# A change to a kernel

A Trainium2 kernel in raw Bass. Each change is traced through the code before it is run; then its result is given, and at the end why.

## The inputs

From the reference program:

~~~python
kernel_name = 'mk_xattn_ffn_d1_seqx_r4_0a30d2'
~~~

The reference program's inputs, by name, type and shape:

~~~text
x: float32 [128, 128, 256]
ctx_1024: float32 [128, 128, 256]
L0_xattn_wq: float32 [256, 256]
L0_xattn_wk: float32 [256, 256]
L0_xattn_wv: float32 [256, 256]
L0_xattn_wo: float32 [256, 256]
L0_ffn_W_in: float32 [256, 1024]
L0_ffn_b_in: float32 [1024]
L0_ffn_W_out: float32 [1024, 256]
L0_ffn_b_out: float32 [256]
~~~

## The kernel

This version passes the check below. Parts that the changes do not touch are left out, as marked.

~~~python
from contextlib import ExitStack
import concourse.bass as bass
from concourse import mybir
ALU = mybir.AluOpType
ACT = mybir.ActivationFunctionType
F32 = mybir.dt.float32
F16 = mybir.dt.float16
I16 = mybir.dt.int16
I32 = mybir.dt.int32
U32 = mybir.dt.uint32
AX_X = mybir.AxisListType.X
AX_XY = mybir.AxisListType.XY
RMAX = bass.bass_isa.ReduceOp.max
P = 128
HD = 16
NH = P // HD
NF = P // 2
KTOP = 4
UNROLL = 8
PEELED = 8
LAST = 5
INT16 = 32767.0
INT8 = 127.0
TINY = 1e-8
EPS = 1e-5
SAVED = 4
FINISH_AT = 4
OUT_AFTER = (4, 5, 6, 7)
C_DFT = 0
C_INV = C_DFT + P
C_ID = C_INV
C_MASK = C_ID + P
C_IOTA = C_MASK + P
C_LOW = C_IOTA + HD
C_KEEP = C_LOW + 1
C_ALL = C_KEEP + 3
W_UP = 64.0
Q_DOWN = 2.0 ** -22
G_UP = P / 2.0
CORR_UP = W_UP * W_UP * Q_DOWN * G_UP
def constants():
# ... lines 42 to 60 left out
    table[:, C_ID:C_ID + P] = np.eye(P)
    table[:, C_MASK:C_MASK + P] = (t[:, None] % NH) == (t[None, :] % NH)
    table[:, C_IOTA:C_IOTA + HD] = np.arange(HD)
    table[:, C_LOW] = t // NH + P
# ... lines 65 to 69 left out
def xattn_ffn_kernel(nc, x, ctx_in, ctx_turned, wq, wk, wv, wo, w_in, b_in, w_out, b_out, table, inv_table, out, x1_dram, h_dram):
    B, L, D = x.shape
    FF = w_in.shape[0]
    DC = D // P
    FC = FF // P
    PAIRS = B // 2
    QUADS = B // 4
    assert L == P and DC == 2 and (PAIRS - PEELED) % UNROLL == 0 and QUADS % 2 == 0
    x_v = x.rearrange("(n b) l d -> n l b d", b=2)
    c_v = ctx_in.rearrange("(n b) l d -> n l b d", b=2)
# ... lines 80 to 82 left out
    with ExitStack() as ctx:
        def sb(name, shape, dt):
            return ctx.enter_context(nc.sbuf_tensor(name, shape, dt))
        def sem(name):
            return ctx.enter_context(nc.semaphore(name))
# ... lines 88 to 97 left out
        win16 = sb("win16", [P, DC, FF], F16)
        wout16 = sb("wout16", [P, FC, D], F16)
        xnt = sb("xnt", [P, PAIRS, DC, 2, P], F32)
        xq = xnt[:, :, :, :, :].bitcast(F16).rearrange("p n c b l -> p (n c b l)").rearrange(
            "p (q s c t) -> p q s c t", q=QUADS, s=2, c=DC)
        b_in_sb = sb("b_in_sb", [P, FC], F32)
        b_out_sb = sb("b_out_sb", [P, D], F32)
        xmax = sb("xmax", [P, PAIRS], F32)
        hmax = sb("hmax", [P, QUADS, FC], F32)
        win_max = sb("win_max", [P, FC], F32)
        win_up = sb("win_up", [P, FC], F32)
        wout_max = sb("wout_max", [P, FC], F32)
        wout_up = sb("wout_up", [P, FC], F32)
        wout_rel = sb("wout_rel", [P, FC], F32)
        z_scale = sb("z_scale", [P, FC], F32)
        one = sb("one", [P, 12], F32)
        x_amax, x_up, h_amax, h_up, y_scale, wo_top, wo_topr, wo_part, xm_part, hm_part = [
            one[:, n:n + 1] for n in range(10)]
        ARENA = 14700
        arena = sb("arena", [P, ARENA], F32)
        at = [0]
        def cut(n, words, shape):
            a = at[0]
            at[0] += n * words
            assert at[0] <= ARENA
            return [arena[:, a + k * words:a + (k + 1) * words].rearrange(shape[0], **shape[1]) for k in range(n)]
        PAIR = ("p (b d) -> p b d", dict(b=2))
        FOUR = ("p (c b l) -> p c b l", dict(c=2, b=2))
# ... lines 126 to 131 left out
        HALVES = ("p (s k) -> p s k", dict(s=2))
# ... lines 133 to 142 left out
        SMALL = ("p (g k) -> p g k", dict(g=4))
# ... lines 144 to 163 left out
        half = cut(1, 2, ("p (b d) -> p b d", dict(b=2)))[0]
        raw = xnt[:, :, :, :, :].rearrange("p n c b l -> p (n c b l)")[:, PAIRS * 512 - 10240:PAIRS * 512]
        w_in_raw = raw[:, 0:2048].rearrange("p (c d) -> p c d", c=FC)
        w_out_raw = raw[:, 2048:4096].rearrange("p (c n) -> p c n", c=FC)
        w_in_i = raw[:, 4096:5120].bitcast(I16).rearrange("p (c d) -> p c d", c=FC)
        w_out_i = raw[:, 5120:6144].bitcast(I16).rearrange("p (c d) -> p c d", c=FC)
        w_in_qt = raw[:, 6144:8192].rearrange("p (c d) -> p c d", c=FC)
        w_attn_raw = raw[:, 8192:10240].rearrange("p (w c n) -> p w c n", w=4, c=DC)
# ... lines 172 to 179 left out
        bank = [ctx.enter_context(nc.psum_tensor(f"bank{n}", [P, 512], F32)) for n in range(8)]
        four = lambda n: bank[n][:, :].rearrange("p (c b l) -> p c b l", c=2, b=2)
        freq = lambda n: bank[n][:, :].rearrange("p (c r b f) -> p c r b f", c=2, r=2, b=2)
        pair = lambda n: bank[n][:, :].rearrange("p (b d) -> p b d", b=2)
        names = """const_in direct_in weights_in w_in_loaded ffn_in w_in_rounded w_in_back w_in_ready
            half_ready p1 p2 rstd1 rstd2 ln1 ln1_stats ln2_stats front_cf front_fx
            cf_out fx_out v_done k_done q_done vt_out q_out q_patched terms_done sums_done inv_done
            sc_top hd_done top_done shift_done exp_done w16_done wrep_done mt_done mt_out ot_done
            ot_out ot_low fx_low cf_low sum_high cs_ready ct_high ct_ready w_high w_split y_done x1_done xn1_done xnt_done xnt_out xmax_part x_chain w_chain ln_chain
            wo_chain sc_chain xmax_all xmax_done x_scale wtop_all xi_done xhi_done xlo_done b_mm
            b_gelu b_max hmax_part hmax_all h_scale c_mm c_gelu c_hq c_hi c_lo c_y c_x1b
            c_out""".split()
        S = {n: sem("s_" + n) for n in names}
        s_x_in = [sem(f"s_x_in{n}") for n in range(UNROLL)]
        s_t_in = sem("s_t_in")
        s_c_in = [sem(f"s_c_in{n}") for n in range(2)]
        s_x1_st = sem("s_x1_st")
        s_x1_ld = [sem(f"s_x1_ld{n}") for n in range(2)]
        s_h_st = [sem(f"s_h_st{n}") for n in range(2)]
        s_h_ld = sem("s_h_ld")
        s_out = [sem(f"s_out{n}") for n in range(2)]
        def wait(eng, s, n):
            if isinstance(n, int) and n <= 0:
                return
            eng.wait_ge(s, n)
        def upto(n):
            return min(n, PAIRS) if isinstance(n, int) else n
        s_passed = sem("s_passed")
        def wait_apart(eng, s, n):
            eng.wait_ge(s, n)
            if not isinstance(n, int):
                eng.sem_inc(s_passed, 1)
        def steps(eng, step, last=LAST):
            for t in range(PEELED):
                step(t, t % UNROLL)
            with eng.Fori(PEELED // UNROLL, PAIRS // UNROLL) as j:
                for k in range(UNROLL):
                    step(j * UNROLL + k, k)
            for t in range(PAIRS, PAIRS + last):
                step(t, t % UNROLL)
        def active(t, lagged):
            if isinstance(t, int):
                return 0 <= t - lagged < PAIRS
            return True
        def landed(t, n):
            return 16 * (t // 2 + 1) if isinstance(t, int) else (t - n % 2) * 8 + 16
        NEW = FC - SAVED
        block = ctx.enter_context(nc.Block())
        @block.sync
        def _(sp):
            sp.dma_start(w_in_raw, w_in.rearrange("(c p) d -> p c d", p=P)).then_inc(S["w_in_loaded"], 16)
            sp.dma_start(cst[:, :], table).then_inc(S["const_in"], 16)
            sp.dma_start(w_out_raw, w_out.rearrange("(c p) n -> p c n", p=P)).then_inc(S["ffn_in"], 16)
            def rows(v, p):
                if isinstance(p, int):
                    return v[p]
                names = "abcde"[:len(v.shape) - 1]
                return v[(bass.ds(p, 1),) + (slice(None),) * (len(v.shape) - 1)].rearrange(
                    f"n {' '.join(names)} -> (n {names[0]}) {' '.join(names[1:])}")
            def load_x(t, n):
                wait(sp, S["x1_done"], t - (UNROLL - 1))
                sp.dma_start(xin[n], rows(x_v, t)).then_inc(s_x_in[n], 16)
            def load_context(t, n):
                wait(sp, S["front_cf"], t - 1)
                sp.dma_start(cin[n % 2], rows(c_v, t)).then_inc(s_c_in[n % 2], 16)
            def load_turned(p):
                wait(sp, S["ct_ready"], p)
                sp.dma_start(cturn, rows(ctx_turned, p)).then_inc(s_t_in, 16)
            load_x(0, 0)
            load_context(0, 0)
            for n, w in enumerate((wq, wv, wo, wk)):
                sp.dma_start(w_attn_raw[:, n, :, :], w.rearrange("(c p) n -> p c n", p=P)).then_inc(S["weights_in"], 16)
            sp.dma_start(inv16[:, :, :, :], inv_table).then_inc(S["direct_in"], 16)
            load_x(1, 1)
            load_context(1, 1)
            sp.dma_start(b_in_sb[:, :], b_in.rearrange("(c p) -> p c", p=P), allow_slow_non_contiguous=True).then_inc(S["ffn_in"], 16)
            sp.dma_start(b_out_sb[:, :], b_out.rearrange("(a n) -> a n", a=1).broadcast_to([P, D])).then_inc(S["ffn_in"], 16)
            def step(t, n):
                if active(t, 0) and not (isinstance(t, int) and t < 2):
                    load_x(t, n)
                if active(t, 1) and not (isinstance(t, int) and t < 3):
                    load_context(t - 1, n - 1)
                if active(t, LAST + 1):
                    p = t - (LAST + 1)
                    wait(sp, S["x1_done"], p + 1)
                    sp.dma_start(rows(x1_v, p), x1).then_inc(s_x1_st, 16)
                if active(t, 2):
                    load_turned(t - 2)
            steps(sp, step, LAST + 1)
            sp.wait_ge(s_x1_st, 16 * PAIRS)
            def store_hidden(q, m):
                sp.wait_ge(S["b_gelu"], q * FC + (FC + SAVED))
                sp.dma_start(rows(h_dram, q), halls[m][:, 0:SAVED, :].rearrange("p f t -> p (f t)")).then_inc(s_h_st[m], 16)
            with sp.Fori(0, QUADS // 2) as i:
                for m in range(2):
                    store_hidden(i * 2 + m, m)
            for m in range(2):
                sp.wait_ge(s_h_st[m], 16 * (QUADS // 2))
            def load_hidden(q):
                wait(sp, S["c_hq"], (q - 1) * FC + SAVED)
                sp.dma_start(hidden_in.rearrange("p f t -> p (f t)"), rows(h_dram, q)).then_inc(s_h_ld, 16)
            def load_x1(q, m):
                wait(sp, s_out[m], 16 * ((q - m) // 2) if isinstance(q, int) else (q - m) * 8)
                sp.dma_start(yq[:, m, :, :], rows(x1_q, q)).then_inc(s_x1_ld[m], 16)
            def store(q, m):
                wait(sp, S["c_out"], (q + 1) * 4)
                sp.dma_start(rows(out_q, q), yq[:, m, :, :]).then_inc(s_out[m], 16)
            sp.wait_ge(S["xlo_done"], QUADS)
            load_hidden(0)
            load_x1(0, 0)
            load_x1(1, 1)
            load_hidden(1)
            with sp.Fori(0, QUADS // 2 - 1) as i:
                for m in range(2):
                    load_hidden(i * 2 + (m + 2))
                    store(i * 2 + m, m)
                    load_x1(i * 2 + (m + 2), m)
            store(QUADS - 2, 0)
            store(QUADS - 1, 1)
            for m in range(2):
                sp.wait_ge(s_out[m], 16 * (QUADS // 2))
        @block.tensor
        def _(pe):
            pe.wait_ge(S["const_in"], 16)
# ... lines 304 to 311 left out
            PARTS = ((0, 0), (1, 0), (0, 1))
            def dft_context(p, n):
                m = n % 2
                wait(pe, s_c_in[m], landed(p, n))
                wait(pe, S["cf_low"], p)
                for c in range(DC):
                    for b in range(2):
                        last = nc.tensor.matmul(freq(1)[:, c, :, b, :], cin[m][:, b, c * P:(c + 1) * P], dft, start=True, stop=True)
                last.then_inc(S["front_cf"], 1)
            def dft_norm(p, n):
                m = n % 2
                wait(pe, S["ln1"], p + 1)
                wait(pe, S["fx_low"], p)
                for c in range(DC):
                    for b in range(2):
                        last = nc.tensor.matmul(freq(2)[:, c, :, b, :], xn[:, b, c * P:(c + 1) * P], dft, start=True, stop=True)
                last.then_inc(S["front_fx"], 1)
            def project_k(p):
                wait(pe, S["cf_low"], p + 1)
                wait(pe, S["terms_done"], p)
                for r in range(2):
                    for c in range(DC):
                        for n, (i, j) in enumerate(PARTS):
                            last = nc.tensor.matmul(bank[3][:, r * D:(r + 1) * D], cf16[:, i, c, r, :], w16[:, j, 3, c, :],
                                                    start=c == 0 and n == 0, stop=c == DC - 1 and n == 2)
                last.then_inc(S["k_done"], 1)
            def project_q(p):
                wait(pe, S["fx_low"], p + 1)
                wait(pe, S["q_patched"], p)
                for r in range(2):
                    for c in range(DC):
                        for n, (i, j) in enumerate(PARTS):
                            last = nc.tensor.matmul(bank[4][:, r * D:(r + 1) * D], fx16[:, i, c, r, :], w16[:, j, 0, c, :],
                                                    start=c == 0 and n == 0, stop=c == DC - 1 and n == 2)
                last.then_inc(S["q_done"], 1)
            def project_v(p, n):
                wait(pe, S["ct_ready"], p + 1)
                wait(pe, S["vt_out"], p)
                for e in range(DC):
                    for c in range(DC):
                        for k, (i, j) in enumerate(PARTS):
                            last = nc.tensor.matmul(bank[6][:, e * D:(e + 1) * D], w16[:, j, 1, c, e * P:(e + 1) * P],
                                                    ct16[:, i, c, :], start=c == 0 and k == 0, stop=c == DC - 1 and k == 2)
                last.then_inc(S["v_done"], 1)
            def mixing(p):
                wait(pe, S["wrep_done"], p + 1)
                wait(pe, S["x1_done"], p)
                for c in range(DC):
                    for b in range(2):
                        last = nc.tensor.transpose(four(0)[:, c, b, :], wrep[:, 2 * c + b, :, :].rearrange("p r h -> p (r h)"), ident)
                last.then_inc(S["mt_done"], 1)
            def turn_ln2(p, n):
                wait(pe, S["xn1_done"], p + 1)
                wait(pe, S["ot_out"], upto(p + 2))
                for c in range(DC):
                    for b in range(2):
                        last = nc.tensor.transpose(four(7)[:, c, b, :], xn1[:, b, c * P:(c + 1) * P], ident)
                last.then_inc(S["xnt_done"], 1)
            def attend(p, n):
                wait(pe, S["mt_out"], p + 1)
                wait(pe, S["vt_out"], p + 1)
                wait(pe, S["xnt_out"], p - 1)
                for c in range(DC):
                    for b in range(2):
                        last = nc.tensor.matmul(four(7)[:, c, b, :], vt[n % 2][:, c, b, :], mt[:, c, b, :], start=True, stop=True)
                last.then_inc(S["ot_done"], 1)
            def project_out(p):
                wait(pe, S["ot_low"], p + 1)
                wait(pe, S["mt_out"], p + 1)
                for b in range(2):
                    for c in range(DC):
                        for n, (i, j) in enumerate(PARTS):
                            last = nc.tensor.matmul(pair(0)[:, b, :], ot16[:, i, c, b, :], w16[:, j, 2, c, :],
                                                    start=c == 0 and n == 0, stop=c == DC - 1 and n == 2)
                last.then_inc(S["y_done"], 1)
            def inverse(p):
                wait(pe, S["cs_ready"], p + 1)
                wait(pe, S["top_done"], p)
                for e in range(DC):
                    for k in range(2):
                        for n, (i, j) in enumerate(PARTS):
                            last = nc.tensor.matmul(bank[5][:, e * D:(e + 1) * D], cs16[:, i, k, e * P:(e + 1) * P],
                                                    inv16[:, j, k, :], start=k == 0 and n == 0, stop=k == 1 and n == 2)
                last.then_inc(S["inv_done"], 1)
            def step(t, n):
                if active(t, 1):
                    dft_context(t - 1, n - 1)
                if active(t, 5):
                    project_out(t - 5)
                if active(t, 1):
                    dft_norm(t - 1, n - 1)
                if active(t, 3):
                    project_v(t - 3, n - 3)
                if active(t, 4):
                    mixing(t - 4)
                if active(t, 1):
                    project_q(t - 1)
                if active(t, 4):
                    attend(t - 4, n - 4)
                if active(t, 2):
                    inverse(t - 2)
                if active(t, 1):
                    project_k(t - 1)
                if active(t, 5):
                    turn_ln2(t - 5, n - 5)
            steps(pe, step)
            pe.wait_ge(S["top_done"], PAIRS)
            pe.wait_ge(S["x1_done"], PAIRS)
            pe.wait_ge(S["xnt_out"], PAIRS)
            def hidden(q, f, b):
                for s in range(2):
                    for c in range(DC):
                        rhs = xq[:, bass.ds(q, 1), s, c, :].rearrange("p q t -> p (q t)")
                        last = nc.tensor.matmul(bank[b][:, :], win16[:, c, f * P:(f + 1) * P], rhs,
                                                start=s == 0 and c == 0, stop=s == 1 and c == DC - 1)
                return last
            with pe.Fori(0, QUADS) as q:
                pe.wait_ge(S["xlo_done"], q + 1)
                for f in range(FC):
                    pe.wait_ge(S["b_gelu"], q * FC + (f + 1))
                    hidden(q, f, f).then_inc(S["b_mm"], 1)
            pe.wait_ge(S["b_gelu"], (QUADS + 1) * FC)
            def output(q, m, tchunk):
                wait(pe, S["c_out"], (q - 1) * 4 + (tchunk + 1))
                for f in range(FC):
                    wait(pe, S["c_lo"], q * FC + (f + 1))
                    for s in range(2):
                        last = nc.tensor.matmul(bank[4 + tchunk][:, 0:D], gbuf[m][:, s, f, tchunk * P:(tchunk + 1) * P],
                                                wout16[:, f, :], start=f == 0 and s == 0, stop=f == FC - 1 and s == 1)
                last.then_inc(S["c_y"], 1)
            def last_in_bank(k):
                return max(n for n in range(NEW) if n % 4 == k % 4)
            def quad(q, m, has_hidden, has_output):
                for f in range(SAVED, FC):
                    k = f - SAVED
                    if has_hidden:
                        wait(pe, S["c_gelu"], q * NEW + (k - 3) if k > 3 else (q - 1) * NEW + (last_in_bank(k) + 1))
                        hidden(q, f, k % 4).then_inc(S["c_mm"], 1)
                    for tchunk in range(4):
                        if has_output and f == OUT_AFTER[tchunk]:
                            output(q - 1, 1 - m, tchunk)
# ... lines 453 to 459 left out
        def _(act):
            def copy(dst, src, done):
                nc.scalar.activation(dst, src, ACT.Copy).then_inc(S[done], 1)
# ... lines 463 to 469 left out
            def normalize(dst, src, rs, nm, done):
                for b in range(2):
                    last = nc.scalar.activation(dst[:, b, :], src[:, b, :], ACT.Identity, bias=nm[:, b, :], scale=rs[:, b, :])
                last.then_inc(S[done], 1)
            def step(t, n):
# ... lines 475 to 522 left out
                if active(t, 3):
                    p = t - 3
                    act.wait_ge(S["w16_done"], p + 1)
                    wait(act, S["mt_done"], p)
                    copy(wrep, wmix.unsqueeze(3).broadcast_to([P, 4, HD, NH]), "wrep_done")
                if active(t, 0):
                    act.wait_ge(S["rstd1"], t + 1)
                    wait(act, S["front_fx"], t)
                    normalize(xn, xin[n], rs1[n % 2], nm1[n % 2], "ln1")
                if active(t, 5):
                    p = t - 5
                    act.wait_ge(S["xnt_done"], p + 1)
                    dst = xnt[:, p, :, :, :] if isinstance(p, int) else xnt[:, bass.ds(p, 1), :, :, :].rearrange("p n c b l -> p (n c) b l")
                    copy(dst, four(7), "xnt_out")
            steps(act, step)
            act.wait_ge(S["x_scale"], 1)
            def gelu(dst, b, f, done):
                nc.scalar.activation(dst, bank[b][:, :], ACT.Gelu, bias=b_in_sb[:, f:f + 1],
                                     scale=z_scale[:, f:f + 1]).then_inc(S[done], 1)
            act.nop().then_inc(S["b_gelu"], FC)
            def first(q, m):
                for f in range(FC):
                    act.wait_ge(S["b_mm"], q * FC + (f + 1))
                    wait(act, S["b_max"], (q - 2) * FC + (f + 1))
                    if f == 0:
                        wait(act, s_h_st[m], 16 * ((q - m) // 2) if isinstance(q, int) else (q - m) * 8)
                    gelu(halls[m][:, f, :], f, f, "b_gelu")
            first(0, 0)
            first(1, 1)
            with act.Fori(1, QUADS // 2) as i:
                first(i * 2, 0)
                first(i * 2 + 1, 1)
            act.wait_ge(S["h_scale"], 1)
            def to_int(q, f, src):
                wait(act, S["c_lo"], q * FC + (f - 3))
                nc.scalar.activation(hq[f % 4], src, ACT.Copy, scale=h_up).then_inc(S["c_hq"], 1)
            def quad(q, m):
                act.wait_ge(s_h_ld, q * 16 + 16)
                for f in range(SAVED):
                    to_int(q, f, hidden_in[:, f, :])
                for f in range(SAVED, FC):
                    k = f - SAVED
                    act.wait_ge(S["c_mm"], q * NEW + (k + 1))
                    wait(act, S["c_hq"], q * FC + (f - 1) if k > 1 else (q - 1) * FC + (FC - 1 + k))
                    gelu(hid[(m * NEW + k) % 2], k % 4, f, "c_gelu")
                    if k > 0:
                        act.wait_ge(S["c_gelu"], q * NEW + k)
                        to_int(q, f - 1, hid[(m * NEW + k - 1) % 2])
                act.wait_ge(S["c_gelu"], q * NEW + NEW)
                to_int(q, FC - 1, hid[(m * NEW + NEW - 1) % 2])
            quad(0, 0)
            quad(1, 1)
            with act.Fori(1, QUADS // 2) as i:
                quad(i * 2, 0)
                quad(i * 2 + 1, 1)
        @block.gpsimd
        def _(pool):
            pool.wait_ge(S["wo_chain"], 1)
            nc.gpsimd.partition_all_reduce(wo_top, wo_part, P, RMAX).then_inc(S["wtop_all"], 1)
            pool.wait_ge(S["w_in_ready"], 2)
            nc.gpsimd.memset(half, -0.5).then_inc(S["half_ready"], 1)
            pool.wait_ge(S["half_ready"], 1)
            def rstd(p, m, mv, rs, nm, stats, chain, taken, done):
                pool.wait_ge(S[stats], p + 1)
                wait_apart(pool, S[stats], p + 1)
                if not isinstance(p, int) or p > 1:
                    wait_apart(pool, S[taken], p - 1)
                nc.gpsimd.tensor_scalar(nm[m], mv[m][:, :, 0:1], -1.0, None, ALU.mult)
                nc.gpsimd.tensor_scalar(rs[m], mv[m][:, :, 1:2], EPS, None, ALU.add).then_inc(S[chain], 1)
                pool.wait_ge(S[chain], p * 2 + 1)
                nc.gpsimd.tensor_tensor(rs[m], rs[m], half, ALU.pow).then_inc(S[chain], 1)
                pool.wait_ge(S[chain], p * 2 + 2)
                nc.gpsimd.tensor_tensor(nm[m], nm[m], rs[m], ALU.mult).then_inc(S[done], 1)
            def step(t, n):
                if active(t, 2):
                    p = t - 2
                    pool.wait_ge(S["terms_done"], p + 1)
                    wait(pool, S["cs_ready"], p)
                    nc.gpsimd.tensor_tensor(csum, prod[:, :, 0, :], prod[:, :, 1, :], ALU.add).then_inc(S["sums_done"], 1)
                if active(t, 2):
                    p = t - 2
                    pool.wait_ge(S["sum_high"], p + 1)
                    nc.gpsimd.tensor_tensor(cs16[:, 1], csum, cs16[:, 0], ALU.subtract).then_inc(S["cs_ready"], 1)
                if active(t, 5):
                    rstd(t - 5, (n - 5) % 2, mv2, rs2, nm2, "ln2_stats", "p2", "xn1_done", "rstd2")
                if active(t, 0):
                    rstd(t, n % 2, mv1, rs1, nm1, "ln1_stats", "p1", "ln1", "rstd1")
                if active(t, 4):
                    pool.wait_ge(S["ot_out"], t - 4 + 1)
                    nc.gpsimd.tensor_tensor(ot16[:, 1], ot32, ot16[:, 0], ALU.subtract).then_inc(S["ot_low"], 1)
                if active(t, 2):
                    p, m = t - 2, n % 2
                    pool.wait_ge(S["ct_high"], p + 1)
                    nc.gpsimd.tensor_tensor(ct16[:, 1], cturn, ct16[:, 0], ALU.subtract).then_inc(S["ct_ready"], 1)
            steps(pool, step)
            pool.wait_ge(S["sc_chain"], 1)
            nc.gpsimd.partition_all_reduce(x_amax, xm_part, P, RMAX).then_inc(S["xmax_all"], 1)
            pool.wait_ge(S["hmax_part"], 1)
            nc.gpsimd.partition_all_reduce(h_amax, hm_part, P, RMAX).then_inc(S["hmax_all"], 1)
            def bias(q, m):
                wait(pool, s_x1_ld[m], 16 * ((q - m) // 2 + 1) if isinstance(q, int) else (q - m) * 8 + 16)
                nc.gpsimd.tensor_tensor(yq[:, m, :, :], yq[:, m, :, :], b_out_sb[:, :].unsqueeze(1).broadcast_to([P, 4, D]),
                                        ALU.add).then_inc(S["c_x1b"], 1)
            with pool.Fori(0, QUADS // 2) as i:
                bias(i * 2, 0)
                bias(i * 2 + 1, 1)
        @block.vector
        def _(dve):
            V = nc.vector
            chain = [0]
            def link(ins):
                chain[0] += 1
                ins.then_inc(S["w_chain"], 1)
                dve.wait_ge(S["w_chain"], chain[0])
            def round_rows(raw, top_, up, ints):
                link(V.tensor_reduce(top_[:, :], raw, AX_X, ALU.max, apply_absolute_value=True))
                link(V.tensor_scalar(top_[:, :], top_[:, :], TINY, None, ALU.max))
                link(V.reciprocal(up[:, :], top_[:, :]))
                link(V.tensor_scalar(up[:, :], up[:, :], INT8, None, ALU.mult))
                link(V.tensor_tensor(ints, raw, up[:, :].unsqueeze(2).broadcast_to([P, FC, D]), ALU.mult))
            dve.wait_ge(S["w_in_loaded"], 16)
            round_rows(w_in_raw, win_max, win_up, w_in_i)
            V.tensor_copy(w_in_qt, w_in_i).then_inc(S["w_in_rounded"], 1)
            dve.wait_ge(S["w_high"], 1)
            flat = lambda v: v.rearrange("p w c n -> p (w c n)")
            V.scalar_tensor_tensor(flat(w16[:, 1]), flat(w_attn_raw), W_UP, flat(w16[:, 0]), ALU.mult, ALU.subtract).then_inc(S["w_split"], 1)
            dve.wait_ge(S["ffn_in"], 48)
            round_rows(w_out_raw, wout_max, wout_up, w_out_i)
            V.tensor_copy(wout16[:, :, :], w_out_i)
            V.tensor_reduce(wo_part, wout_max[:, :], AX_X, ALU.max).then_inc(S["wo_chain"], 1)
            for f in range(FC // 2, FC):
                dve.wait_ge(S["w_in_back"], f + 1)
                last = V.tensor_copy(win16[:, :, f * P:(f + 1) * P], bank[f][:, 0:D].rearrange("p (c e) -> p c e", c=DC))
            last.then_inc(S["w_in_ready"], 1)
            dve.wait_ge(S["wtop_all"], 1)
            link(V.reciprocal(wo_topr, wo_top))
            link(V.tensor_scalar(wout_rel[:, :], wout_max[:, :], wo_topr, None, ALU.mult))
            dve.wait_ge(S["w_in_ready"], 2)
            def statistics1(t, n):
                wait(dve, s_x_in[n], 16 * (t // UNROLL + 1) if isinstance(t, int) else (t - n) * (16 // UNROLL) + 16)
                wait(dve, S["ln1_stats"], t)
                for b in range(2):
                    last = V.bn_stats(st1[:, b, :], xin[n][:, b, :])
                last.then_inc(S["ln_chain"], 1)
            def moments1(t, n):
                m = n % 2
                wait_apart(dve, S["ln_chain"], t + 1)
                if not isinstance(t, int) or t > 1:
                    wait_apart(dve, S["rstd1"], t - 1)
                for b in range(2):
                    last = V.bn_aggr(mv1[m][:, b, :], st1[:, b, :])
                last.then_inc(S["ln1_stats"], 1)
            def spread(p, n):
                m = n % 2
                dve.wait_ge(S["hd_done"], p + 1)
                V.tensor_tensor(hot, cst[:, C_IOTA:C_IOTA + HD].unsqueeze(1).unsqueeze(3).broadcast_to([P, 4, HD, KTOP]),
                                head_dim_i.unsqueeze(2).broadcast_to([P, 4, HD, KTOP]), ALU.is_equal).then_inc(S["w_chain"], 1)
                dve.wait_ge(S["exp_done"], p + 1)
                V.tensor_reduce(ssum[:, :, 0:1], ex[m], AX_X, ALU.add).then_inc(S["w_chain"], 1)
            def select(p, n):
                m = n % 2
                dve.wait_ge(S["w_chain"], p * 5 + (base + 1))
                V.tensor_tensor(hot, hot, ex[m].unsqueeze(2).broadcast_to([P, 4, HD, KTOP]), ALU.mult).then_inc(S["w_chain"], 1)
                dve.wait_ge(S["w_chain"], p * 5 + (base + 2))
                V.reciprocal(rsum[:, :, 0:1], ssum[:, :, 0:1]).then_inc(S["w_chain"], 1)
                dve.wait_ge(S["w_chain"], p * 5 + (base + 3))
                wait(dve, S["wrep_done"], p)
                V.tensor_reduce(wmix, hot, AX_X, ALU.add).then_inc(S["w_chain"], 1)
            def weigh(p):
                dve.wait_ge(S["w_chain"], p * 5 + (base + 5))
                V.tensor_tensor(wmix, wmix, rsum[:, :, 0:1].broadcast_to([P, 4, HD]), ALU.mult).then_inc(S["w16_done"], 1)
            def mix_out(p):
                dve.wait_ge(S["mt_done"], p + 1)
                wait(dve, S["ot_done"], p)
                V.tensor_tensor(mt.rearrange("p c b l -> p (c b) l"), four(0).rearrange("p c b l -> p (c b) l"),
                                mask.unsqueeze(1).broadcast_to([P, 4, P]), ALU.mult).then_inc(S["mt_out"], 1)
            def take_low(dst, src, high, ready, done, p):
                dve.wait_ge(S[ready], p + 1)
                V.tensor_tensor(dst, src, high, ALU.subtract).then_inc(S[done], 1)
            def patch_q(p):
                dve.wait_ge(S["q_out"], p + 1)
                V.scalar_tensor_tensor(qs[:, 2, :], bank[4][:, D:2 * D], drop, qs[:, 2, :], ALU.mult, ALU.add).then_inc(S["q_patched"], 1)
            def products(p):
                dve.wait_ge(S["k_done"], p + 1)
                wait(dve, S["cs_ready"], p)
                ps = bank[3][:, :].rearrange("p (r e) -> p r e", r=2)
                V.tensor_tensor(prod[:, 0, :, :], qs[:, 0:2, :], ps, ALU.mult)
                dve.wait_ge(S["q_patched"], p + 1)
                V.tensor_tensor(prod[:, 1, :, :], qs[:, 1:3, :], ps, ALU.mult).then_inc(S["terms_done"], 1)
            def residual(p, n):
                dve.wait_ge(S["y_done"], p + 1)
                wait(dve, s_x1_st, p * 16)
                wait(dve, S["xn1_done"], p)
                V.scalar_tensor_tensor(x1, pair(0), 1.0 / W_UP, xin[n], ALU.mult, ALU.add).then_inc(S["x1_done"], 1)
            def statistics2(p):
                dve.wait_ge(S["x1_done"], p + 1)
                wait(dve, S["ln2_stats"], p)
                for b in range(2):
                    last = V.bn_stats(st2[:, b, :], x1[:, b, :])
                last.then_inc(S["x_chain"], 1)
            def moments2(p, n):
                m = n % 2
                wait_apart(dve, S["x_chain"], p + 1)
                if not isinstance(p, int) or p > 1:
                    wait_apart(dve, S["rstd2"], p - 1)
                for b in range(2):
                    last = V.bn_aggr(mv2[m][:, b, :], st2[:, b, :])
                last.then_inc(S["ln2_stats"], 1)
            def magnitude(p, n):
                wait_apart(dve, S["xn1_done"], p + 1)
                V.tensor_reduce(xmax[:, bass.ds(p, 1)], xn1, AX_XY, ALU.max, apply_absolute_value=True).then_inc(S["xmax_part"], 1)
            def top_values(p, n):
                m = n % 2
                wait_apart(dve, S["inv_done"], p + 1)
                for g in range(4):
                    last = V.max(top[m][:, g, :], four(5)[:, g // 2, g % 2, :])
                last.then_inc(S["sc_top"], 1)
            def top_places(p, n):
                m = n % 2
                dve.wait_ge(S["sc_top"], p * 2 + 1)
                wait(dve, S["exp_done"], p)
                V.tensor_tensor(shift, top[m][:, :, 0:KTOP], top[m][:, :, 0:1].broadcast_to([P, 4, KTOP]), ALU.subtract).then_inc(S["shift_done"], 1)
                for g in range(4):
                    last = V.max_index(lag[m][:, g, :], top[m][:, g, :], four(5)[:, g // 2, g % 2, :])
                last.then_inc(S["top_done"], 1)
            def negate_lags(p, n):
                m = n % 2
                dve.wait_ge(S["top_done"], p + 1)
                V.scalar_tensor_tensor(head_dim_i, lag[m][:, :, 0:KTOP], -1.0, low.unsqueeze(1).broadcast_to([P, 4, KTOP]),
                                       ALU.mult, ALU.add).then_inc(S["sc_top"], 1)
            def head_lags(p):
                dve.wait_ge(S["sc_top"], p * 2 + 2)
                V.tensor_scalar(head_dim_i, head_dim_i, HD - 1, None, ALU.bitwise_and).then_inc(S["hd_done"], 1)
            base = chain[0]
            def step(t, n):
                if active(t, 1):
                    take_low(cf16[:, 1].rearrange("p c r k -> p (c r k)"), bank[1][:, :],
                             cf16[:, 0].rearrange("p c r k -> p (c r k)"), "cf_out", "cf_low", t - 1)
                if active(t, 5):
                    residual(t - 5, (n - 5) % UNROLL)
                if active(t, 3):
                    head_lags(t - 3)
                if active(t, 5):
                    statistics2(t - 5)
                if active(t, 1):
                    take_low(fx16[:, 1].rearrange("p c r k -> p (c r k)"), bank[2][:, :],
                             fx16[:, 0].rearrange("p c r k -> p (c r k)"), "fx_out", "fx_low", t - 1)
                if active(t, 5):
                    moments2(t - 5, n - 5)
                if active(t, 4):
                    mix_out(t - 4)
                if active(t, 3):
                    spread(t - 3, n - 3)
                if active(t, 0):
                    statistics1(t, n)
                if active(t, 3):
                    select(t - 3, n - 3)
                if active(t, 0):
                    moments1(t, n)
                if active(t, 3):
                    weigh(t - 3)
                if active(t, 1):
                    patch_q(t - 1)
                if active(t, 2):
                    top_values(t - 2, n - 2)
                if active(t, 5):
                    magnitude(t - 5, n - 5)
                if active(t, 2):
                    top_places(t - 2, n - 2)
                if active(t, 1):
                    products(t - 1)
                if active(t, 2):
                    negate_lags(t - 2, n - 2)
            steps(dve, step)
            sc = [0]
            def then(ins):
                sc[0] += 1
                ins.then_inc(S["sc_chain"], 1)
                dve.wait_ge(S["sc_chain"], sc[0])
            dve.wait_ge(S["xmax_part"], PAIRS)
            dve.wait_ge(s_x1_st, 16 * PAIRS)
            then(V.tensor_reduce(xm_part, xmax[:, :], AX_X, ALU.max))
            dve.wait_ge(S["xmax_all"], 1)
            then(V.tensor_scalar(x_amax, x_amax, TINY, None, ALU.max))
            then(V.reciprocal(x_up, x_amax))
            then(V.tensor_scalar(x_up, x_up, INT16, None, ALU.mult))
            then(V.tensor_scalar(z_scale[:, :], win_max[:, :], x_amax, 1.0 / INT8, ALU.mult, ALU.mult))
            V.tensor_scalar(z_scale[:, :], z_scale[:, :], 1.0 / INT16, None, ALU.mult).then_inc(S["x_scale"], 1)
            def round_x(q):
                src = xnt[:, bass.ds(q * 2, 2), :, :, :].rearrange("p n c b l -> p c n (b l)")
                wait(dve, S["xlo_done"], q)
                V.tensor_scalar(xi, src, x_up, None, ALU.mult).then_inc(S["xi_done"], 1)
                dve.wait_ge(S["xi_done"], q + 1)
                V.tensor_copy(xq[:, bass.ds(q, 1), 0, :, :].rearrange("p q c t -> p (q c t)"),
                              xi.rearrange("p c n t -> p (c n t)")).then_inc(S["xhi_done"], 1)
                dve.wait_ge(S["xhi_done"], q + 1)
                V.tensor_tensor(xq[:, bass.ds(q, 1), 1, :, :].rearrange("p q c t -> p (q c t)"),
                                xi.rearrange("p c n t -> p (c n t)"),
                                xq[:, bass.ds(q, 1), 0, :, :].rearrange("p q c t -> p (q c t)"),
                                ALU.subtract).then_inc(S["xlo_done"], 1)
            dve.wait_ge(S["xnt_out"], PAIRS)
            round_x(0)
            def largest(q, m):
                for f in range(FC):
                    dve.wait_ge(S["b_gelu"], q * FC + (f + 1 + FC))
                    V.tensor_reduce(hmax[:, bass.ds(q, 1), f], halls[m][:, f, :], AX_X, ALU.max,
                                    apply_absolute_value=True).then_inc(S["b_max"], 1)
            with dve.Fori(0, QUADS // 2 - 1) as i:
                round_x(i * 2 + 1)
                largest(i * 2, 0)
                round_x(i * 2 + 2)
                largest(i * 2 + 1, 1)
            round_x(QUADS - 1)
            largest(QUADS - 2, 0)
            largest(QUADS - 1, 1)
            for m in range(2):
                dve.wait_ge(s_h_st[m], 16 * (QUADS // 2))
            dve.wait_ge(S["b_max"], QUADS * FC)
            V.tensor_reduce(hm_part, hmax[:, :, :], AX_XY, ALU.max).then_inc(S["hmax_part"], 1)
            dve.wait_ge(S["hmax_all"], 1)
            then(V.tensor_scalar(h_amax, h_amax, TINY, None, ALU.max))
            then(V.reciprocal(h_up, h_amax))
            then(V.tensor_scalar(y_scale, h_amax, wo_top, 1.0 / INT8, ALU.mult, ALU.mult))
            then(V.tensor_scalar(y_scale, y_scale, 1.0 / INT16, None, ALU.mult))
            V.tensor_scalar(h_up, h_up, INT16, None, ALU.mult).then_inc(S["h_scale"], 1)
            dve.wait_ge(S["h_scale"], 1)
            def round_h(q, m, has_output=True):
                def high(f):
                    dve.wait_ge(S["c_hq"], q * FC + (f + 1))
                    if f == 0:
                        wait(dve, S["c_y"], (q - 1) * 4)
                    V.tensor_scalar(gbuf[m][:, 0, f, :], hq[f % 4], wout_rel[:, f:f + 1], None, ALU.mult).then_inc(S["c_hi"], 1)
                def rest(f):
                    dve.wait_ge(S["c_hi"], q * FC + (f + 1))
                    V.scalar_tensor_tensor(gbuf[m][:, 1, f, :], hq[f % 4], wout_rel[:, f:f + 1], gbuf[m][:, 0, f, :],
                                           ALU.mult, ALU.subtract).then_inc(S["c_lo"], 1)
                high(0)
                for f in range(1, FC):
                    high(f)
                    rest(f - 1)
                    if has_output and f >= FINISH_AT and f - FINISH_AT < 3:
                        finish(q - 1, 1 - m, f - FINISH_AT)
                rest(FC - 1)
                if has_output:
                    finish(q - 1, 1 - m, 3)
            def finish(q, m, k):
                if k == 0:
                    dve.wait_ge(S["c_x1b"], q + 1)
                dve.wait_ge(S["c_y"], q * 4 + (k + 1))
                V.scalar_tensor_tensor(yq[:, m, k, :], bank[4 + k][:, 0:D], y_scale, yq[:, m, k, :],
                                       ALU.mult, ALU.add).then_inc(S["c_out"], 1)
            round_h(0, 0, False)
            round_h(1, 1)
            with dve.Fori(1, QUADS // 2) as i:
                round_h(i * 2, 0)
                round_h(i * 2 + 1, 1)
            for k in range(4):
                finish(QUADS - 1, 1, k)
_INS = ["x", "ctx_1024", "ctx_turned", "L0_xattn_wq", "L0_xattn_wk", "L0_xattn_wv", "L0_xattn_wo",
        "L0_ffn_W_in", "L0_ffn_b_in", "L0_ffn_W_out", "L0_ffn_b_out"]
def kernel(**inputs):
# ... lines 884 to 892 left out
    for name in _INS:
# ... lines 894 to 900 left out
        args.append(nc.dram_tensor(f"in_{name}", a.shape, _mybir.dt.from_np(a.dtype), kind="ExternalInput").ap())
    for name, table in zip(("table", "inverse_table"), constants()):
        arrays[name] = table
        args.append(nc.dram_tensor(name, table.shape, _mybir.dt.from_np(table.dtype), kind="ExternalInput").ap())
    shape = inputs["x"].shape
    args.append(nc.dram_tensor("out_0", shape, _mybir.dt.float32, kind="ExternalOutput").ap())
    args.append(nc.dram_tensor("x1_scratch", shape, _mybir.dt.float32, kind="Internal").ap())
    args.append(nc.dram_tensor("hidden_scratch", (shape[0] // 4, P, SAVED * 4 * P), _mybir.dt.float32, kind="Internal").ap())
# ... lines 909 to 911 left out
~~~

## The check

Each version is built for the chip and then run in the instruction-level simulator with its race detector on. The run must end, and the outputs must be finite and agree with the reference within bounds. A version can fail by a data race, a semaphore race, a deadlock, NaN or inf, wrong values, a read of memory that it has not written, or a refusal by the build. The simulator fills memory that was never written with NaN and refuses most reads of bytes that still belong to an earlier tile.

## Change 1, to the kernel above

~~~diff
--- before.py
+++ after.py
@@ -24,7 +24,7 @@
 TINY = 1e-8
 EPS = 1e-5
 SAVED = 4
-FINISH_AT = 4
+FINISH_AT = 6
 OUT_AFTER = (4, 5, 6, 7)
 C_DFT = 0
 C_INV = C_DFT + P
~~~

### Trace

1. The diff has one hunk: `FINISH_AT` goes from 4 to 6. Only `round_h` in the vector block reads it, as `if has_output and f >= FINISH_AT and f - FINISH_AT < 3: finish(q - 1, 1 - m, f - FINISH_AT)`. Through `finish` it touches `bank[4 + k]`, `yq[:, m, k, :]`, the waits on `c_y` and `c_x1b`, and the increment of `c_out`. No shape or allocation moves.

2. The value of FC. `w_in_raw = raw[:, 0:2048].rearrange("p (c d) -> p c d", c=FC)` with D = 256 gives FC = 8. Then NEW = 4. `raw` needs 10240 words out of PAIRS * 512, so PAIRS is at least 20. With the multiple-of-8 assert, PAIRS is at least 24 and QUADS at least 12.

3. Which chunks are finished? The loop is `for f in range(1, FC)`, so f runs 1 to 7.
   - Old value 4: f = 4, 5, 6 give k = 0, 1, 2, and the tail gives k = 3. Four increments of `c_out` per quad.
   - New value 6: f = 6, 7 give k = 0, 1. f = 8 does not occur. The tail gives k = 3. Chunk k = 2 is never finished, so each quad gives three increments.
   - Only the closing loop `for k in range(4): finish(QUADS - 1, 1, k)` gives four.

4. Who counts on four? PE: `wait(pe, S["c_out"], (q - 1) * 4 + (tchunk + 1))` in `output`. Sync: `wait(sp, S["c_out"], (q + 1) * 4)` in `store`. Vector is the only engine incrementing `c_out`.

5. First trips. `output(0, ...)` has thresholds -3, -2, -1, 0, which `wait` skips. `round_h(1)` runs finish(0,0), (0,1), (0,3), so `c_out` = 3. `output(1, ...)` needs 1, 2, 3, 4. The first three pass. The 4 comes from finish(1,0) in `round_h(2)` at f = 6. Is that reachable? high(6) needs `c_hq` >= 23, that is to_int(2,6). ScalarE issues it after its wait for hidden(2,7). PE issues hidden(2,7) at f = 7 before output(1, chunk 3), so it is reachable. `round_h(2)` ends with `c_out` = 6.

6. Can the shortage make a race before any stall? Each real finish now has a lower ordinal than its waiter expects. finish(1,0) is increment 4 while output(2, chunk 0) waits for 5. finish(1,3) is increment 6 while `store(1, 1)` waits for 8. Bank 6 is written twice by PE with no reader between, on one in-order engine. Waits are stricter than required, so no overlap appears. `store(0, 0)` passes at `c_out` = 4, writing chunk 2 as x1 plus bias without the FFN term: wrong data, but ordered.

7. Next trip, PE in quad(3), issuing output(2, ...), with thresholds 5, 6, 7, 8. `c_out` = 6 after `round_h(2)`. Chunks 0 and 1 pass. At f = 6 PE issues hidden(3,6), then output(2, chunk 2) waits for `c_out` >= 7.
   - The 7th increment is finish(2,0), in `round_h(3)` at f = 6, after high(6).
   - high(6) waits for `c_hq` >= 3*8 + 7 = 31, which is to_int(3,6).
   - In ScalarE's `quad`, to_int(q, f - 1) for f = 7 sits behind `act.wait_ge(S["c_mm"], q * NEW + (k + 1))` with k = 3, so `c_mm` >= 16, which is hidden(3,7).
   - PE issues hidden(3,7) only at f = 7, behind the blocked output(2, chunk 2).

   The cycle is PE on Vector, Vector on ScalarE, ScalarE on PE. Nothing else raises any of these semaphores.

8. Does an omitted part of PE's `quad` schedule matter? The calls after `quad` are not printed. Even if that interleaving were looser, the next trip has its own cycle: `c_out` is at most 11 after finish(3,1), output(3, chunk 3) needs 12, and finish(3,3) needs `c_y` >= 16 from that very output. QUADS of at least 12 makes this trip certain.

9. Does sync supply what precedes the stall? finish(2,0) needs `c_x1b` >= 3, hence load_x1(2,0), after `store(0, 0)` at `c_out` 4, which step 5 reached. load_hidden(3) follows it and also proceeds. So the stall in step 7 is met, not an earlier one.

10. Weighing: skipping chunk 2 would also spoil values, but the run should never end. The deficit in `c_out` should stop PE, Vector and ScalarE around quad 3 on every schedule, ahead of any output comparison. The forecast is a hang.

Verdict before the run: it deadlocks (chance of passing: 1 in 100).

### Result

The version deadlocked.

~~~text
DeadlockException: Deadlock detected!
simulate(): machine quiescent with 8 timeline(s) still parked — deadlock:
  Core 0: DVE waits for ACT, ACT waits for PE, PE waits for DVE.
  The program has branches, so an instruction said to be still to come may never run.
  Core 0: DVE is stuck at I-6363 (TensorScalarPtr, kernel.py:854): s_c_hq (Sem175) is 30 and must be >= 31. ACT I-3795 (Activation, kernel.py:558) adds 1 on each pass of its loop, and ACT is stuck in that loop at I-3920; 15 more instructions would add to it.
  Core 0: ACT is stuck at I-3920 (RegisterAlu, just before kernel.py:540): s_c_mm (Sem173) is 15 and must be >= 16. PE I-2333 (Matmult, kernel.py:425) adds 1 on each pass of its loop, and PE is stuck in that loop at I-2603; 7 more instructions would add to it.
  Core 0: PE is stuck at I-2603 (EventSemaphore, just before kernel.py:439): s_c_out (Sem180) is 6 and must be >= 7. DVE I-6302 (TensorScalarPtr, kernel.py:872) adds 1 on each pass of its loop, and DVE is stuck in that loop at I-6363; 9 more instructions would add to it.
  Core 0: PL is stuck at I-4534 (TensorTensor, kernel.py:624): s_x1_ld1 (Sem194) is 16 and must be >= 32. SP I-372 (DMACopy, kernel.py:283) would add 16, but comes 3 instructions after I-6438, where SP is stuck.
  Core 0: SP is stuck at I-6438 (FusedRegOps, just before kernel.py:286): s_c_out (Sem180) is 6 and must be >= 8. DVE I-6302 (TensorScalarPtr, kernel.py:872) adds 1 on each pass of its loop, and 
~~~

## Trying a fix

Steps 3 and 7 found this fault: DVE at s_c_hq 30 of 31, ACT at s_c_mm 15 of 16, PE at s_c_out 6 of 7; the message is cut inside SP's line. The tail of round_h must finish every chunk that FINISH_AT = 6 leaves out of the loop.

~~~diff
--- before.py
+++ after.py
@@ -865,5 +865,6 @@
                 rest(FC - 1)
                 if has_output:
-                    finish(q - 1, 1 - m, 3)
+                    for k in range(min(3, FC - FINISH_AT), 4):
+                        finish(q - 1, 1 - m, k)
             def finish(q, m, k):
                 if k == 0:
~~~

The tail now starts at k = 2, so each quad finishes chunks 0, 1, 2, 3 in order and raises c_out four times, as PE and sync count. The later finishes need outputs that PE issues in the same quad, behind counts from the quad before; rest(7) still precedes the tail, so ScalarE is not held. The new risk is two adjacent c_out increments in the tail, but both come from Vector in order, as with b_max. A pass is very likely. Chance of passing: 95 in 100.

The patched version passed the check.

The run confirms that the patch cures the fault: with chunk 2 finished in the tail, the count, the order and the outputs hold; the patched version was not run on a chip. `FINISH_AT = 6` is kept and no wait is added. What is given up is a place for chunk 2 inside the loop over f, between `rest(f - 1)` and `high(f + 1)`; it now follows `rest(FC - 1)`. The run exercised `min(3, FC - FINISH_AT)` only at its value 2.

## Why change 1 failed

The rule comes from the code: the increments of `c_out` per quad must equal the four that `output` and `store` assume. Before the change, f = 4, 5 and 6 with the fixed tail covered all four chunks, since FC - FINISH_AT was at least 3. The cycle is made of real semaphore waits on in-order streams, so a chip would hang too (not run).

The trace in hindsight. Step 7 decided it, with the stall and the counts that the run then reported; step 3 had found the cause. One sentence is false. Step 6 says that each real finish has a lower ordinal than its waiter expects, but finish(0,0) and finish(0,1) are increments 1 and 2, exactly what output(1, chunk 0) and output(1, chunk 1) wait for, so those two waits are not stricter than required either. The ordinals fall behind only from finish(0,3) on, and no wait becomes looser than required, so the conclusion of step 6 stands.

Step 7 leaned on the unprinted calls of PE's `quad`, and step 8 gave a fallback in case they interleave differently; the message shows that the stall of step 7 was met first. The result settles step 9: SP passed `store(0, 0)` and stopped at `store(1, 1)`. Step 6 also named chunk 2 stored without the FFN term; the patched version lacks that fault, because all four chunks are finished.

To carry over. When a constant shifts the start of work spread over a bounded loop, list the loop values that still qualify and compare the increments per trip with the multiplier in every wait on that semaphore.
